# A change to a kernel

A Trainium2 kernel in raw Bass. Each change is traced through the code before it is run; then its result is given, and at the end why.

## The inputs

From the reference program:

~~~python
kernel_name = 'mk_xattn_ffn_d2_seqx_r8_b44a02'
~~~

The reference program's inputs, by name, type and shape:

~~~text
x: float32 [64, 64, 128]
ctx_1024: float32 [64, 64, 128]
mask_1x1xSxS2_ik0: int32 [1, 1, 64, 64]
mask_BxSxS2_ik1: int32 [64, 64, 64]
L0_xattn_w_q: float32 [128, 128]
L0_xattn_w_k: float32 [128, 128]
L0_xattn_w_v: float32 [128, 128]
L0_xattn_w_o: float32 [128, 128]
L0_ffn_w_router: float32 [8, 128]
L0_ffn_w1: float32 [128, 2048]
L0_ffn_w2: float32 [2048, 128]
L1_xattn_wq_kernel: float32 [128, 128]
L1_xattn_wq_bias: float32 [128]
L1_xattn_wk_kernel: float32 [128, 128]
L1_xattn_wk_bias: float32 [128]
L1_xattn_wv_kernel: float32 [128, 128]
L1_xattn_wv_bias: float32 [128]
L1_xattn_wo_kernel: float32 [128, 128]
L1_xattn_wo_bias: float32 [128]
L1_ffn_router_w: float32 [8, 128]
L1_ffn_w1: float32 [8, 128, 512]
L1_ffn_w2: float32 [8, 512, 128]
~~~

## The kernel

This version passes the check below. Parts that the changes do not touch are left out, as marked.

~~~python
import numpy as np
import concourse.bass as bass
from concourse import mybir
from contextlib import ExitStack
F32, F16, BF16 = mybir.dt.float32, mybir.dt.float16, mybir.dt.bfloat16
I32, U32 = mybir.dt.int32, mybir.dt.uint32
ALU, ACT, AX = mybir.AluOpType, mybir.ActivationFunctionType, mybir.AxisListType
B, S, D, H = 64, 64, 128, 16
HD = D // H
P = 128
T = B * S
NT = T // P
SB = 4
ST_TOK = SB * S
STEPS = B // SB
PAIRS = SB // 2
G = 4
HPG = H // G
HP = H // 2
STACK = 4
E = 8
# ... lines 22 to 25 left out
ROW = D + 2
# ... lines 27 to 35 left out
        self.sem, self.per = sem, per
    def after(self, n, k=None):
        return n * self.per + (self.per if k is None else k)
def build(nc, a, out):
    ctx = ExitStack()
    with ctx:
# ... lines 42 to 47 left out
        def signal(name, per=1):
            return Signal(sem(name), per)
# ... lines 50 to 53 left out
        rows = [sb(f"rows{p}", [P, PAIRS, ROW]) for p in range(2)]
        token2 = sb("token2", [P, NT])
# ... lines 56 to 65 left out
        ident_b = cstb[:, 0:P]
# ... lines 67 to 72 left out
        wk = [[sb(f"wk{l}{s}", [P, D], F16) for s in range(2)] for l in range(2)]
        wv = [[sb(f"wv{l}{s}", [P, D], F16) for s in range(2)] for l in range(2)]
        wo = [[sb(f"wo{l}{s}", [P, D], F16) for s in range(2)] for l in range(2)]
        wr = [[sb(f"wr{l}{s}", [P, E], F16) for s in range(2)] for l in range(2)]
        w1 = [[sb(f"w1{l}{s}", [P, E * FF[l]], F16) for s in range(2)] for l in range(2)]
        w2 = [[sb(f"w2{l}{s}", [P, E * FT[l] * D], F16) for s in range(2)] for l in range(2)]
# ... lines 79 to 85 left out
        bias3 = sb("bias3", [3, 3, D], BF16)
# ... lines 87 to 99 left out
        xn = sb("xn", [P, 2, D])
        xn2 = sb("xn2", [P, 2, D])
# ... lines 102 to 111 left out
        nmax = sb("nmax", [P, PAIRS, H])
        nm1 = sb("nm1", [P, PAIRS, H])
        nm3 = sb("nm3", [P, PAIRS, 3, H], BF16)
        nmt = sb("nmt", [3 * H, ST_TOK], BF16)
        p_f = sb("p_f", [P, HP, ST_TOK])
        attn_f = kbd[0][:, :, :, :, :].rearrange("p g b h t -> p (g b h t)").bitcast(F32)[:, 0:8 * D].rearrange("p (n d) -> p n d", d=D)
        cst_f = kbd[1][:, :, :, :, :].rearrange("p g b h t -> p (g b h t)").bitcast(F32)[:, 0:(5 + HP) * P]
        p_rows = p_f[0:3, :, :].rearrange("p h t -> p (h t)").rearrange("p (n d) -> p n d", d=D)
        bias_row, brow_t = p_rows[:, 0:4], p_rows[:, 4:8]
        brow_parts = [p_rows[:, 8:12], p_rows[:, 12:16], p_rows[:, 8:12]]
        p_hi = sb("p_hi", [P, HP, ST_TOK], F16)
        p_lo = sb("p_lo", [P, HP, ST_TOK], F16)
        rden = sb("rden", [P, PAIRS, H])
        o = sb("o", [P, PAIRS, D])
# ... lines 126 to 132 left out
        chosen_f = sb("chosen_f", [P, PAIRS, 2])
        onehot = sb("onehot", [P, PAIRS, 2, E], BF16)
        run = sb("run", [P, E])
        slot_all = sb("slot_all", [P, PAIRS, E])
        slot_one = sb("slot_one", [P, PAIRS, 2, E])
        slot_f = sb("slot_f", [P, PAIRS, 2])
        slot_u = [sb(f"slot_u{p}", [P, PAIRS, 2], U32) for p in range(2)]
# ... lines 140 to 145 left out
        tcmp, tadd = (p_f[:, :, :].rearrange("p h t -> p (h t)")[:, c:c + SLOT_TILES * E].rearrange("p (i e) -> p i e", e=E)
# ... lines 147 to 155 left out
        hf = [p_f[:, 2 * p:2 * p + 2, :].rearrange("p h t -> p (h t)") for p in range(2)]
        h_hi = [p_hi[:, 2 * p:2 * p + 2, :].rearrange("p h t -> p (h t)") for p in range(2)]
        h_lo = [p_lo[:, 2 * p:2 * p + 2, :].rearrange("p h t -> p (h t)") for p in range(2)]
        ys = [p_f[:, 4 + p // 2, (p % 2) * D:(p % 2 + 1) * D] for p in range(FU)]
        dst = sb("dst", [P, FU], U32)
        YT, YB = 4, 3
        yb = [stage[:, p * 2 * YT * D:(p + 1) * 2 * YT * D].rearrange("p (t k d) -> p t k d", k=2, d=D) for p in range(YB)]
        fill = sb("fill", [P, ROW])[:, :]
        W01 = ctx.enter_context(nc.psum_tensor("W01", [P, 1024], F32))
        W = [W01[:, 0:512], W01[:, 512:1024], ps("W2"), ps("W3")]
        SC = [ps(f"SC{i}") for i in range(2)]
        SCT = [ps(f"SCT{i}") for i in range(2)]
# ... lines 168 to 176 left out
        ln1 = signal("ln1", 7)
        rs1 = signal("rs1")
# ... lines 179 to 191 left out
        vl = signal("vl", 2)
        s_mm = signal("s_mm", 4)
        mx = signal("mx", 4)
        nms = signal("nms", 4)
        nt_mm = signal("nt_mm")
        nt_ev = signal("nt_ev")
        st_mm = signal("st_mm", 4)
        ex = signal("ex", 8)
        pl = signal("pl", 4)
        pv_mm = signal("pv_mm")
        pvn = signal("pvn", 4)
        ot_mm = signal("ot_mm")
        ot_hi = signal("ot_hi")
        ot_lo = signal("ot_lo")
        oo_mm = signal("oo_mm")
# ... lines 207 to 214 stand in the diff
        slotted = signal("slotted")
        scattered = signal("scattered", 16 * 2 * PAIRS)
        rt_mm = signal("rt_mm")
        rt_hi = signal("rt_hi")
        rt_lo = signal("rt_lo")
        lg_mm = signal("lg_mm")
        top = signal("top", 4)
        rr_dve = sem("rr_dve")
# ... lines 223 to 257 left out
        def wait_step(eng, sig, l, j, k=None):
            if isinstance(j, int):
                j = min(j, STEPS - 1)
                if l * STEPS + j < 0:
                    return
            eng.wait_ge(sig.sem, sig.after(l * STEPS + j, k))
        def apart(eng):
            eng.sem_inc(passed, 1)
# ... lines 266 to 277 left out
        def in_range(j):
            return not isinstance(j, int) or 0 <= j < STEPS
# ... lines 280 to 282 left out
        def prologue_sync(sp):
# ... lines 284 to 290 left out
            sp.dma_start(stage[:, 2048:4096].rearrange("p (k d) -> p k d", d=D), w_dram[0, "w2"]).then_inc(ld_ffw[1], 16)
# ... lines 292 to 294 left out
            sp.dma_start(stage[:, :].rearrange("p (k d) -> p k d", d=D), w_dram[1, "w2"]).then_inc(ld_ffw[3], 16)
# ... lines 296 to 467 left out
        def between_pool(pool, i):
            if i in (0, STEPS - 1):
# ... lines 470 to 472 left out
                nc.gpsimd.partition_all_reduce(amax[:, cols], amax[:, cols], P, bass.bass_isa.ReduceOp.absmax).then_inc(pre_pool, 1)
        def between_act(act, i):
            n = {2: 0, 3: 1, STEPS + 1: 2, STEPS + 2: 3}.get(i)
            if n is not None:
                w, l, col, src = FFW[n]
                act.wait_ge(pre_dve, mark["ffw_scale", l])
                nc.scalar.activation(w[l][0][:, :], src, ACT.Copy, scale=scl[:, col[l]:col[l] + 1]).then_inc(pre_act, 1)
# ... lines 480 to 483 left out
        def mask1_pe(pe):
            pe.wait_ge(pre_dve, mark["biasn1"])
            for u in range(NT // 8):
                if u >= 2:
                    pe.wait_ge(pre_act, HI_DONE + 4 + u - 1)
                for t in range(8):
                    last = nc.tensor.transpose(W[2 + u % 2][0:S, t * S:(t + 1) * S].bitcast(BF16), biasn1[:, 8 * u + t, :], ident_b)
                last.then_inc(pre_pe, 1)
            pe.wait_ge(pre_act, HI_DONE + 4 + NT // 8)
        def mask1_act(act):
            for u in range(NT // 8):
                act.wait_ge(pre_pe, NT // 4 + 2 + u)
                nc.scalar.activation(biast1[:, u * 1024:(u + 1) * 1024], W[2 + u % 2][0:S, :].bitcast(BF16), ACT.Copy).then_inc(pre_act, 1)
        def prologue_pool(pool):
            absmax = bass.bass_isa.ReduceOp.absmax
            pool.wait_ge(pre_dve, mark["amax"])
            nc.gpsimd.partition_all_reduce(amax[:, :], amax[:, :], P, absmax).then_inc(pre_pool, 1)
        def prologue_act(act):
            c = Chain(act, pre_act)
            act.wait_ge(pre_dve, mark["scales"])
            for u in range(NT // 4):
                act.wait_ge(pre_pe, u + 1)
                c(nc.scalar.activation(ctx_hi[:, u * 512:(u + 1) * 512], W[u % 4][:, :], ACT.Copy, scale=scl[:, CTX:CTX + 1]))
            for w, l, m, col in ATTN_W:
                hi, src = dst_src(w, l, 0, m)
                c(nc.scalar.activation(hi, src, ACT.Copy, scale=scl[:, col[l]:col[l] + 1]))
            for l in range(2):
                c(nc.scalar.activation(wr[l][0][:, :], rt_f[:, l, :], ACT.Copy, scale=scl[:, WR[l]:WR[l] + 1]))
            act.wait_ge(pre_pe, NT // 4 + 1)
            c(nc.scalar.activation(biast0[:, :], W[0][0:S, 0:S // 2].bitcast(BF16), ACT.Copy))
            mark["pre_act"] = c.n
            c.wait()
        def prologue_pe(pe):
            pe.wait_ge(ld["ctx"], 16)
            pe.wait_ge(ld["cst"], 32)
            for u in range(NT // 4):
                if u >= 4:
                    pe.wait_ge(pre_dve, mark["ctx_lo", u - 4])
                for t in range(4):
                    last = nc.tensor.transpose(W[u % 4][:, t * P:(t + 1) * P], ctx_nat[:, 4 * u + t, :], ident)
                last.then_inc(pre_pe, 1)
            pe.wait_ge(pre_dve, mark["biasn0"])
            nc.tensor.transpose(W[0][0:S, 0:S // 2].bitcast(BF16), biasn0[0:S, :], ident_b[0:S, 0:S]).then_inc(pre_pe, 1)
            pe.wait_ge(pre_act, mark["pre_act"])
            pe.wait_ge(pre_dve, mark["pre_dve"])
        def tok(j):
            return j * ST_TOK, j * PAIRS
        LOGITS = slice(ST_TOK, ST_TOK + PAIRS * E)
        RANKS = slice(LOGITS.stop, LOGITS.stop + (PAIRS + 1) * E)
        def attn_pe(pe, l):
            def scores(j, p, u):
# ... lines 535 to 542 left out
                msk = biasn0[:, :] if l == 0 else biasn1[:, j * PAIRS + pair, :]
                nc.tensor.matmul(bank[:, :].rearrange("p (h k) -> p h k", k=S), ident_b,
                                 msk.unsqueeze(1).to_broadcast([P, 8, S]), start=True, stop=True)
                for gl in range(2):
                    g = 2 * hf_ + gl
                    for b2 in range(2):
                        b = 2 * pair + b2
                        last = nc.tensor.matmul(
# ... lines 551 to 553 left out
                last.then_inc(s_mm.sem, 1)
            def transposed_scores(j, p, u):
                bank = SCT[u % 2]
                if u >= 2:
                    wait_step(pe, ex, l, j, 2 * (u - 1))
                else:
                    wait_step(pe, ex, l, j - 1, 2 * (u + 3))
                if u == 0:
                    wait_step(pe, nt_ev, l, j)
                if l == 0:
                    msk = biast0[:, :].unsqueeze(1).to_broadcast([S, 2 * SB, S])
                    o_ = bank[:, :].rearrange("p (r q) -> p r q", q=S)
                else:
                    msk = biast1[:, bass.ds(j * ST_TOK, ST_TOK)].unsqueeze(1).to_broadcast([S, 2, ST_TOK])
                    o_ = bank[:, :].rearrange("p (r q) -> p r q", r=2)
                apart(pe)
                nc.tensor.matmul(o_, dup_b, msk, start=True, stop=True)
                for v in range(2):
                    hp = 2 * u + v
                    g, hh = hp // 2, hp % 2
                    for b in range(SB):
                        nc.tensor.matmul(bank[:, v * ST_TOK + b * S:v * ST_TOK + (b + 1) * S],
                                         kbd[p][:, g, b, 2 * hh:2 * hh + 2].rearrange("p h k -> p (h k)"),
                                         kq[p][:, g, ST_TOK + b * S:ST_TOK + (b + 1) * S], start=False, stop=True,
                                         skip_group_check=True)
                    last = nc.tensor.matmul(bank[:, v * ST_TOK:(v + 1) * ST_TOK], sel_b[:, hp, :], nmt[:, :],
                                            start=False, stop=True, skip_group_check=True)
                last.then_inc(st_mm.sem, 1)
            def weigh(j, p):
                wait_step(pe, pl, l, j)
                wait_step(pe, vl, l, j + 1)
                wait_step(pe, nt_ev, l, j + 1)
                wait_step(pe, rt_lo, l, j - 2)
                for pair in range(PAIRS):
                    for hp in range(HP):
                        o_ = W[pair][:, 0:288].rearrange("p (b w) -> p b w", b=2)[:, :, hp * 18:(hp + 1) * 18]
                        q_ = slice(pair * P, (pair + 1) * P)
                        ph, plo = p_hi[:, hp, q_], p_lo[:, hp, q_]
                        vh_, vl_ = (v_[p][:, 2 * pair:2 * pair + 2, hp].rearrange("p b a c -> p b (a c)") for v_ in (v_hi, v_lo))
                        nc.tensor.matmul(o_, ph, vh_, start=True, stop=False)
                        nc.tensor.matmul(o_, ph, vl_, start=False, stop=False)
                        last = nc.tensor.matmul(o_, plo, vh_, start=False, stop=True)
                last.then_inc(pv_mm.sem, 1)
            def transposes(bank, src, sig, n=2):
                for t in range(n):
                    last = nc.tensor.transpose(bank[:, t * P:(t + 1) * P], src(t), ident)
                last.then_inc(sig.sem, 1)
            def proj(out_, pairs_):
                for k, (lhs, rhs) in enumerate(pairs_):
                    last = nc.tensor.matmul(out_, lhs, rhs, start=(k == 0), stop=(k == len(pairs_) - 1))
                return last
            ones3 = ones_b[0:3, :].unsqueeze(1).to_broadcast([3, 2, P])
            def keys_queries(j):
                c_hi, c_lo = ctx_hi[:, bass.ds(j * ST_TOK, ST_TOK)], ctx_lo[:, bass.ds(j * ST_TOK, ST_TOK)]
                for w, o0, r_hi_, r_lo_, bi in ((wk, 0, c_hi, c_lo, 1), (wq, ST_TOK, x_hi[:, :], x_lo[:, :], 0)):
                    w_hi, w_lo = w[l][0][:, :], w[l][1][:, :]
                    last = proj(W[2][:, o0:o0 + ST_TOK], [(w_hi, r_hi_), (w_hi, r_lo_), (w_lo, r_hi_)])
                    if l == 1:
                        last = nc.tensor.matmul(W[2][:, o0:o0 + ST_TOK].rearrange("p (a b) -> p a b", a=2),
                                                bias3[:, bi, :], ones3, start=False, stop=True, skip_group_check=True)
                last.then_inc(kq_mm.sem, 1)
            def stack(j, g):
                if g == 0:
                    wait_step(pe, kq_lo, l, j)
                if g >= 2:
                    wait_step(pe, sk_ev, l, j, g - 1)
                elif g == 1:
                    wait_step(pe, xr, l, j - 3)
                    wait_step(pe, top, l, j - 4)
                    wait_step(pe, ranked, l, j - 5, 2)
                for w in range(2):
                    o_ = W[2 + g % 2][:, w * ST_TOK:(w + 1) * ST_TOK]
                    last = proj(o_, [(pick[:, 2 * w + s_, g].rearrange("p k x -> p (k x)"), nat[:, s_, w * ST_TOK:(w + 1) * ST_TOK])
                                     for s_ in range(2)])
                last.then_inc(sk_mm.sem, 1)
# ... lines 629 to 662 stand in the diff
                    for b in range(SB):
# ... lines 664 to 671 stand in the diff
                    transposes(W[2], lambda t: xn[:, t, :], xt_mm)
                if in_range(i):
                    scores(i, p, 0)
                    scores(i, p, 1)
                if in_range(i - 1):
                    transposed_scores(i - 1, q, 3)
                if in_range(i):
                    scores(i, p, 2)
                if in_range(i):
                    wait_step(pe, sk_ev, l, i)
                else:
                    wait_step(pe, xr, l, i - 3)
                    wait_step(pe, top, l, i - 4)
                    wait_step(pe, ranked, l, i - 5, 2)
                if in_range(i - 4):
                    wait_step(pe, hot, l, i - 4)
                    for t, parts in enumerate(([(upper_b, 0)], [(upper_b, 1), (ones_b, 0)], [(ones_b, 0), (ones_b, 1)])):
                        last = proj(W[3][:, RANKS.start + t * E:RANKS.start + (t + 1) * E],
                                    [(m_, onehot[:, t2, k, :]) for m_, t2 in parts for k in range(2)])
                    last.then_inc(rank_mm.sem, 1)
                if in_range(i - 3):
                    wait_step(pe, rt_lo, l, i - 3)
                    for t in range(2):
                        h_, l_ = r_hi[:, t * P:(t + 1) * P], r_lo[:, t * P:(t + 1) * P]
                        last = proj(W[3][:, LOGITS.start + t * E:LOGITS.start + (t + 1) * E], [(h_, wr[l][0][:, :]), (h_, wr[l][1][:, :]), (l_, wr[l][0][:, :])])
                    last.then_inc(lg_mm.sem, 1)
                if in_range(i - 2):
                    wait_step(pe, ot_lo, l, i - 2)
                    for t in range(2):
                        h_, l_ = o_hi[:, t * P:(t + 1) * P], o_lo[:, t * P:(t + 1) * P]
                        last = proj(W[3][:, t * D:(t + 1) * D], [(h_, wo[l][0][:, :]), (h_, wo[l][1][:, :]), (l_, wo[l][0][:, :])])
                        if l == 1:
                            last = nc.tensor.matmul(W[3][:, t * D:(t + 1) * D], ones_b[0:3, :], bias3[:, 2, :], start=False, stop=True,
                                                    skip_group_check=True)
                    last.then_inc(oo_mm.sem, 1)
                if in_range(i):
                    scores(i, p, 3)
# ... lines 709 to 714 stand in the diff
            keys_queries(0)
            steps(pe, body)
        def attn_act(act, l):
            def exponentials(j, g):
                wait_step(act, st_mm, l, j, g + 1)
                if g == 0:
                    wait_step(act, pv_mm, l, j - 1)
                wait_step(act, pl, l, j - 1, g + 1)
                src = SCT[g % 2][:, :].rearrange("p (h q) -> p h q", h=2)
                nc.scalar.activation(p_f[:, 2 * g:2 * g + 2, :], src, ACT.Exp, scale=der[:, l, ESC:ESC + 1]).then_inc(ex.sem, 1)
                nc.scalar.activation(p_hi[:, 2 * g:2 * g + 2, :], src, ACT.Exp, scale=der[:, l, ESC:ESC + 1]).then_inc(ex.sem, 1)
            def stack(j, p, g):
                wait_step(act, sk_mm, l, j, g + 1)
                if g == 0:
                    wait_step(act, st_mm, l, j - 2)
                nc.scalar.activation(kq[p][:, g, :], W[2 + g % 2][:, :], ACT.Copy).then_inc(sk_ev.sem, 1)
            def last_head(j, p, g):
                wait_step(act, sk_ev, l, j, g + 2)
                nc.scalar.activation(kbd[p][:, g:g + 2, :, 3, :], kq[p][:, g:g + 2, 0:ST_TOK].rearrange("p g (b k) -> p g b k", k=S), ACT.Copy,
                                     scale=headmask[:, 3:4]).then_inc(kb_a.sem, 1)
            def context_twice(j):
                wait_step(act, v_mm, l, j - 1)
                for cd, c_ in ((cd_hi, ctx_hi), (cd_lo, ctx_lo)):
                    src = c_[:, bass.ds(j * ST_TOK, ST_TOK)].rearrange("p (b k) -> p b k", k=S)
                    nc.scalar.activation(cd[:, :, :, :], src.unsqueeze(2).to_broadcast([P, SB, 2, S]), ACT.Copy).then_inc(cdup.sem, 1)
            def keys_queries(j):
                wait_step(act, kq_mm, l, j)
                wait_step(act, sk_mm, l, j - 1)
                nc.scalar.activation(nat[:, 0, :], W[2][:, :], ACT.Copy, scale=DOWN).then_inc(kq_hi.sem, 1)
            def x_halves(j):
                wait_step(act, xt_mm, l, j)
# ... lines 746 to 778 stand in the diff
                    x_halves(i + 1)
                if in_range(i):
                    wait_step(act, v_mm, l, i)
                    wait_step(act, pv_mm, l, i - 2)
                    for h2 in range(2):
                        hs = slice(h2 * S, (h2 + 1) * S)
                        src = W[0][hs, :].rearrange("p (b h a c) -> p (b h) a c", b=SB, a=2, c=HD)[:, :, h2, :]
                        nc.scalar.activation(v_hi[p][hs].rearrange("p b h a c -> p (b h) a c")[:, :, h2, 0:HD], src, ACT.Copy,
                                             scale=DOWN).then_inc(vh.sem, 1)
                if in_range(i - 1):
# ... lines 789 to 796 stand in the diff
                apart(dve)
                for t in range(2):
                    nc.vector.bn_stats(stat[:, which, t, :], src(t)).then_inc(sig.sem, 1)
                for t in range(2):
                    dve.wait_ge(sig.sem, sig.after(l * STEPS + j, t + 1))
                    apart(dve)
                    nc.vector.bn_aggr(mv[:, which, t, :], stat[:, which, t, :]).then_inc(sig.sem, 1)
                dve.wait_ge(sig.sem, sig.after(l * STEPS + j, 4))
                nc.vector.tensor_scalar(ve[:, which, :], mv[:, which, :, 1], 1e-5, None, ALU.add).then_inc(sig.sem, 1)
            def norm(sig, rsig, which, src, dst_, l_, j):
                wait_step(dve, rsig, l, j)
                for t in range(2):
                    nc.vector.tensor_scalar(dst_(t), src(t), mv[:, which, t, 0:1], rs[:, which, t:t + 1],
                                            ALU.subtract, ALU.mult).then_inc(sig.sem, 1)
            def ln1_stats(j):
                stats(ln1, 0, lambda t: x[:, j * PAIRS + t, :], l, j)
            def ln1_norm(j):
                wait_step(dve, xt_mm, l, j - 1)
                norm(ln1, rs1, 0, lambda t: x[:, j * PAIRS + t, :], lambda t: xn[:, t, :], l, j)
            def lo_of(out_, in0, s_, in1, sig, op0=ALU.mult):
                nc.vector.scalar_tensor_tensor(out=out_, in0=in0, scalar=s_, in1=in1, op0=op0, op1=ALU.subtract).then_inc(sig.sem, 1)
# ... lines 818 to 830 left out
            def sums(j):
                wait_step(dve, pv_mm, l, j)
                for b2 in range(2):
                    nc.vector.reciprocal(rden[rows_of[b2], :, :], num[b2][:, :, :, HD]).then_inc(pvn.sem, 1)
            def outputs(j, b2):
# ... lines 836 to 838 left out
                nc.vector.tensor_tensor(o[rows_of[b2], :, :].rearrange("p r (h c) -> p r h c", c=HD), num[b2][:, :, :, 0:HD],
                                        rden[rows_of[b2], :, :].unsqueeze(3).to_broadcast([S, PAIRS, H, HD]), ALU.mult).then_inc(pvn.sem, 1)
            rk = W[3][:, RANKS].rearrange("p (t e) -> p t e", e=E)
            num = [W01[b2 * S:(b2 + 1) * S, :].rearrange("p (r w) -> p r w", r=PAIRS)[:, :, b2 * 144:(b2 + 1) * 144]
# ... lines 843 to 847 left out
            def body(i, p):
                if in_range(i - 3):
                    j = i - 3
                    wait_step(dve, rt_mm, l, j - 1)
                    wait_step(dve, kept, l, j - 1)
                    norm(ln2, rs2, 1, lambda t: x[:, j * PAIRS + t, :], lambda t: xn2[:, t, :], l, j)
                if in_range(i + 1):
                    ln1_stats(i + 1)
                if in_range(i - 2):
                    wait_step(dve, ot_hi, l, i - 2)
                    lo_of(o_lo[:, :], W[0][:, 0:ST_TOK], bv_col[:, l:l + 1], o_hi[:, :], ot_lo, ALU.add)
                if in_range(i):
                    heads_apart(i, p, 0)
                if in_range(i - 4):
                    wait_step(dve, chosen, l, i - 4)
                    wait_step(dve, rank_mm, l, i - 5)
                    nc.vector.tensor_tensor(onehot[:, :, :, :].rearrange("p t k e -> p (t k) e"),
                                            iota8.unsqueeze(1).to_broadcast([P, 2 * PAIRS, E]),
                                            chosen_f[:, :, :].rearrange("p t k -> p (t k)").unsqueeze(2).to_broadcast([P, 2 * PAIRS, E]),
# ... lines 867 to 879 left out
                if in_range(i):
                    wait_step(dve, vh, l, i)
                    for h2 in range(2):
# ... lines 883 to 885 left out
                        lo_of(lo, src, DOWN, hi, vl)
                if in_range(i):
# ... lines 888 to 891 left out
                    wait_step(dve, nt_mm, l, j - 1)
                    nc.vector.tensor_copy(nm3[:, :, 0, :], nmax[:, :, :]).then_inc(nms.sem, 1)
                    wait_step(dve, nms, l, j, 1)
                    nc.vector.tensor_tensor(nm1[:, :, :], nmax[:, :, :], nm3[:, :, 0, :], ALU.subtract).then_inc(nms.sem, 1)
                    wait_step(dve, nms, l, j, 2)
                    nc.vector.tensor_copy(nm3[:, :, 1, :], nm1[:, :, :]).then_inc(nms.sem, 1)
                    wait_step(dve, nms, l, j, 3)
                    nc.vector.tensor_tensor(nm3[:, :, 2, :], nm1[:, :, :], nm3[:, :, 1, :], ALU.subtract).then_inc(nms.sem, 1)
                if in_range(i + 1):
                    keys_queries(i + 1)
                if in_range(i - 2):
                    j = i - 2
                    wait_step(dve, oo_mm, l, j)
                    xj = x[:, bass.ds(j * PAIRS, 2), :].rearrange("p t d -> p (t d)")
                    nc.vector.scalar_tensor_tensor(out=xj, in0=W[3][:, 0:ST_TOK], scalar=der[:, l, OSC:OSC + 1], in1=xj,
                                                   op0=ALU.mult, op1=ALU.add).then_inc(xr.sem, 1)
                    wait_step(dve, xr, l, j)
                    stats(ln2, 1, lambda t: x[:, j * PAIRS + t, :], l, j)
                if in_range(i - 3):
                    j = i - 3
                    wait_step(dve, lg_mm, l, j)
                    wait_step(dve, oo_mm, l, i - 2)
                    wait_step(dve, chosen, l, j - 1)
                    for t in range(2):
                        apart(dve)
                        nc.vector.max(top8[:, t, :], W[3][:, LOGITS.start + t * E:LOGITS.start + (t + 1) * E]).then_inc(top.sem, 1)
                    for t in range(2):
                        wait_step(dve, top, l, j, t + 1)
                        apart(dve)
                        nc.vector.max_index(top8i[:, t, :], top8[:, t, :], W[3][:, LOGITS.start + t * E:LOGITS.start + (t + 1) * E]).then_inc(top.sem, 1)
                if in_range(i - 4):
                    j = i - 4
                    wait_step(dve, rank_mm, l, j)
                    if in_range(i - 2):
                        wait_step(dve, oo_mm, l, i - 2)
                    elif in_range(i - 3):
                        wait_step(dve, lg_mm, l, i - 3)
                    wait_step(dve, ranked, l, j - 1)
                    nc.vector.tensor_tensor(slot_all[:, :, :], rk[:, 0:PAIRS, :], run[:, :].unsqueeze(1).to_broadcast([P, PAIRS, E]),
                                            ALU.add).then_inc(ranked.sem, 1)
                if in_range(i - 1):
                    sums(i - 1)
                if in_range(i - 4):
                    j = i - 4
                    wait_step(dve, ranked, l, j, 1)
                    nc.vector.tensor_tensor(run[:, :], run[:, :], rk[:, PAIRS, :], ALU.add).then_inc(ranked.sem, 1)
                    wait_step(dve, slotted, l, j - 1)
                    nc.vector.tensor_tensor(slot_one[:, :, :, :], onehot[:, :, :, :], slot_all[:, :, :].unsqueeze(2).to_broadcast([P, PAIRS, 2, E]),
                                            ALU.mult).then_inc(ranked.sem, 1)
                if in_range(i - 1):
                    outputs(i - 1, 0)
                if in_range(i - 4):
                    wait_step(dve, ranked, l, i - 4, 3)
                    nc.vector.tensor_reduce(slot_f[:, :, :].rearrange("p t k -> p (t k)"), slot_one[:, :, :, :].rearrange("p t k e -> p (t k) e"),
# ... lines 946 to 951 stand in the diff
            nc.vector.tensor_copy(run[:, :], base8).then_inc(run_set, 1)
            dve.wait_ge(run_set, l + 1)
            if l:
                dve.wait_ge(comb, 1)
            ln1_stats(0)
            ln1_norm(0)
            if l:
                dve.wait_ge(comb, NCH)
            x_halves(0)
            keys_queries(0)
            steps(dve, body, (lambda i: between_dve(dve, pre, i)) if l == 0 else None)
        def attn_pool(pool, l):
            def power(which, lsig, rsig, j):
# ... lines 965 to 996 stand in the diff
                    j = i - 3
                    wait_step(pool, top, l, j)
                    wait_step(pool, hot, l, j - 1)
                    apart(pool)
                    nc.gpsimd.tensor_copy(chosen_f[:, :, :], top8i[:, :, 0:2]).then_inc(chosen.sem, 1)
                    nc.gpsimd.tensor_copy(lg8[:, bass.ds(j * PAIRS, 2), :], top8[:, :, :]).then_inc(chosen.sem, 1)
                    wait_step(pool, chosen, l, j, 1)
# ... lines 1004 to 1013 stand in the diff
            def step(ins):
                c(ins)
                c.wait()
            ve_ = nc.vector
            bc = lambda v: v.to_broadcast([P, NT, E])
            step(ve_.tensor_tensor(cnt[:, 0, :], run[:, :], base8, ALU.subtract))
            step(ve_.tensor_copy(run_i[:, :], run[:, :]))
            mark["route_counts", l] = c.n
            step(ve_.tensor_scalar(cnt_i[:, :], cnt[:, 0, :], P - 1.0, None, ALU.add))
            step(ve_.tensor_scalar(cnt_i[:, :], cnt_i[:, :], 7, None, ALU.arith_shift_right))
            step(ve_.tensor_copy(cnt[:, 1, :], cnt_i[:, :]))
            for r_, s_ in enumerate((1, 2, 4)):
                a_, b_ = cnt[:, 1 + r_, :], cnt[:, 2 + r_, :]
                step(ve_.tensor_copy(b_[:, 0:s_], a_[:, 0:s_]))
                step(ve_.tensor_tensor(b_[:, s_:], a_[:, s_:], a_[:, 0:E - s_], ALU.add))
            incl = cnt[:, 4, :]
            step(ve_.tensor_scalar(cnt[:, 5, :], cnt[:, 1, :], -float(P), float(CAP), ALU.mult, ALU.add))
            step(ve_.tensor_tensor(tcmp, iotat.unsqueeze(2).to_broadcast([P, SLOT_TILES, E]),
                                   incl.unsqueeze(1).to_broadcast([P, SLOT_TILES, E]), ALU.is_ge))
            step(ve_.tensor_reduce(texp[:, :], tcmp[:, :, 0:E - 1], AX.X, ALU.add))
            step(ve_.tensor_copy(texp_i[:, :], texp[:, :]))
            step(ve_.tensor_tensor(tadd, tcmp, cnt[:, 5, :].unsqueeze(1).to_broadcast([P, SLOT_TILES, E]), ALU.mult))
            step(ve_.tensor_reduce(first[:, :], tadd, AX.X, ALU.add))
            step(ve_.scalar_tensor_tensor(out=first[:, :], in0=iotat, scalar=float(P), in1=first[:, :], op0=ALU.mult, op1=ALU.add))
# ... lines 1038 to 1042 left out
            wait_step(dve, chosen, l, STEPS - 1)
            step(ve_.tensor_tensor(ra, lg8[:, :, :], bc(lg8[:, :, 0:1]), ALU.subtract))
            mark["route_exp", l] = c.n
            dve.wait_ge(rr_act, l + 1)
            step(ve_.tensor_reduce(rsm[:, 0, :], rb, AX.X, ALU.add))
            step(ve_.tensor_tensor(rsm[:, 1, :], rb[:, :, 0], rb[:, :, 1], ALU.add))
            if l == 1:
                step(ve_.scalar_tensor_tensor(out=rsm[:, 1, :], in0=rsm[:, 0, :], scalar=1e-9, in1=rsm[:, 1, :], op0=ALU.mult, op1=ALU.add))
# ... lines 1051 to 1058 left out
        def tiles(eng, body, before=None):
# ... lines 1060 to 1079 left out
        def expert_sync(sp, l, row_regs):
            sp.wait_ge(rr_dve, mark["route_counts", l])
            sp.load(row_regs, run_i[0:1, :])
            for e in range(E):
                row = sp.snap(row_regs[e], min_val=e * CAP, max_val=e * CAP + T)
                sp.dma_start(slots_dram[l][bass.ds(row, P), :], fill).then_inc(spared, 16)
            sp.wait_ge(rr_dve, mark["route_texp", l])
            wait_step(sp, scattered, l, STEPS - 1)
# ... lines 1088 to 1090 left out
            def load_rows(i):
                if isinstance(i, int) and i == SLOT_TILES:
                    return
                sp.load(row_regs, first_i[0:1, bass.ds(i, FU)])
                for k in range(FU):
                    row[k] = sp.snap(row_regs[k], min_val=0, max_val=SPARE_TILE)
            def body(i, u):
# ... lines 1098 to 1101 left out
                sp.dma_start(xs[u][:, :], slots_dram[l][bass.ds(row[u], P), :]).then_inc(xs_ld[u], 16)
# ... lines 1103 to 1106 left out
        def expert_pe(pe, l, expert_regs):
# ... lines 1108 to 1113 left out
            def load_experts(i):
                lo = 0 if isinstance(i, int) and i == 0 else -LAG_D
                hi = 0 if isinstance(i, int) and i == SLOT_TILES else FU
                pe.load(expert_regs[lo + LAG_D:hi + LAG_D], texp_i[0:1, bass.ds(i + lo, hi - lo)])
                for k in range(lo, hi):
                    expert[k] = pe.snap(expert_regs[k + LAG_D], min_val=0, max_val=E - 1)
            def body(i, u):
                p, q = u % 2, 1 - u % 2
                if in_tiles(i):
                    pe.wait_ge(xs_ld[u], (i // FU + 1 + l * (SLOT_TILES // FU)) * 16)
                    nc.tensor.transpose(W[p][:, 0:P], xs[u][:, 0:D], ident).then_inc(f_mm.sem, 1)
                if in_tiles(i - 1):
# ... lines 1126 to 1128 left out
                    for h in range(ft):
                        whi, wlo = (w1[l][s][:, bass.ds(e * n1 + h * P, P)] for s in range(2))
                        for k, (lh, r) in enumerate(((whi, xs_hi[q]), (whi, xs_lo[q]), (wlo, xs_hi[q]))):
                            last = nc.tensor.matmul(SC[q][:, h * P:(h + 1) * P], lh, r[:, :], start=(k == 0), stop=(k == 2))
                    last.then_inc(fu_mm.sem, 1)
                if in_tiles(i - LAG_D):
# ... lines 1135 to 1139 left out
                    for h in range(ft):
                        vhi, vlo = (w2[l][s][:, bass.ds(e * (ft * D) + h * D, D)] for s in range(2))
                        hh, hl = h_hi[p][:, h * P:(h + 1) * P], h_lo[p][:, h * P:(h + 1) * P]
                        for k, (lh, r) in enumerate(((hh, vhi), (hl, vhi), (hh, vlo))):
                            last = nc.tensor.matmul(SCT[p][:, 0:D], lh, r, start=(h == 0 and k == 0), stop=(h == ft - 1 and k == 2))
                    last.then_inc(fd_mm.sem, 1)
            tiles(pe, body, load_experts)
        def expert_act(act, l):
# ... lines 1148 to 1151 left out
            def body(i, u):
# ... lines 1153 to 1158 left out
                if in_tiles(i - LAG_Y):
# ... lines 1160 to 1162 left out
                    nc.scalar.activation(ys[v], SCT[q][:, 0:D], ACT.Copy, scale=der[:, l, YSC:YSC + 1]).then_inc(fy.sem, 1)
                if in_tiles(i):
                    wt(act, f_mm, l, i)
                    wt(act, fu_mm, l, i, back=2)
                    nc.scalar.activation(xs_hi[p][:, :], W[p][:, 0:P], ACT.Copy, scale=LN_UP).then_inc(fx_hi.sem, 1)
            tiles(act, body)
        def expert_dve(dve, l):
# ... lines 1170 to 1174 left out
            def body(i, u):
# ... lines 1176 to 1181 left out
                if in_tiles(i):
                    dve.wait_ge(xs_ld[u], (i // FU + 1 + l * (SLOT_TILES // FU)) * 16)
                    wait_sent(dve, l, i, u)
                    nc.vector.scalar_tensor_tensor(out=dst[:, u:u + 1], in0=xs[u][:, D + 1:D + 2], scalar=texp[:, bass.ds(i, 1)],
                                                   in1=xs[u][:, D:D + 1], op0=ALU.not_equal, op1=ALU.add).then_inc(fdst.sem, 1)
                if in_tiles(i - LAG_H):
                    j = i - LAG_H
                    wt(dve, fh_hi, l, j)
                    nc.vector.scalar_tensor_tensor(out=h_lo[q][:, 0:FF[l]], in0=hf[q][:, 0:FF[l]], scalar=der[:, l, HS:HS + 1],
                                                   in1=h_hi[q][:, 0:FF[l]], op0=ALU.mult, op1=ALU.subtract).then_inc(fh_lo.sem, 1)
                if in_tiles(i):
                    wt(dve, fx_hi, l, i)
                    wt(dve, fu_mm, l, i, back=2)
                    nc.vector.scalar_tensor_tensor(out=xs_lo[p][:, :], in0=W[p][:, 0:P], scalar=LN_UP, in1=xs_hi[p][:, :],
                                                   op0=ALU.mult, op1=ALU.subtract).then_inc(fx_lo.sem, 1)
# ... lines 1197 to 1216 left out
        def combine_dve(dve, l):
            for m in range(l * NCH, (l + 1) * NCH):
                dve.wait_ge(y_ld[m % YB], 16 * (m // YB + 1))
                for t in range(YT):
                    n = (m - l * NCH) * YT + t
                    nc.vector.scalar_tensor_tensor(out=x[:, n, :], in0=yb[m % YB][:, t, 0, :], scalar=gate[:, 0, n:n + 1],
                                                   in1=x[:, n, :], op0=ALU.mult, op1=ALU.add).then_inc(added1, 1)
        def combine_act(act, l):
            act.wait_ge(rr_dve, mark["route_gate", l])
            for m in range(l * NCH, (l + 1) * NCH):
                act.wait_ge(y_ld[m % YB], 16 * (m // YB + 1))
                for t in range(YT):
                    n = (m - l * NCH) * YT + t
                    y2 = yb[m % YB][:, t, 1, :]
                    nc.scalar.activation(y2, y2, ACT.Copy, scale=gate[:, 1, n:n + 1]).then_inc(weighed2, 1)
        def combine_pool(pool, l):
            for m in range(l * NCH, (l + 1) * NCH):
# ... lines 1234 to 1236 left out
                nc.gpsimd.tensor_tensor(x[:, n:n + YT, :], x[:, n:n + YT, :], yb[m % YB][:, :, 1, :], ALU.add).then_inc(comb, 1)
        block = ctx.enter_context(nc.Block())
        @block.vector
        def _(dve):
# ... lines 1241 to 1243 left out
            for l in range(2):
                attn_dve(dve, l, pre)
                wait_step(dve, ranked, l, STEPS - 1)
# ... lines 1247 to 1342 left out
~~~

## The check

Each version is built for the chip and then run in the instruction-level simulator with its race detector on. The run must end, and the outputs must be finite and agree with the reference within bounds. A version can fail by a data race, a semaphore race, a deadlock, NaN or inf, wrong values, a read of memory that it has not written, or a refusal by the build. The simulator fills memory that was never written with NaN and refuses most reads of bytes that still belong to an earlier tile. The race detector takes semaphore waits and drains, with what follows from them, as order. Queue order serves between TensorE's matmuls and transposes, except in the row-tile case below; on another engine it does not order a compute instruction's write after an earlier compute instruction's read, whatever the distance. It also counts as data races, when nothing orders them, two engines on one PSUM bank and 32-partition quadrant, reads included; two matmuls from different row tiles of one tiling mode into one bank and quadrant; and two Pool instructions in which different Q7 cores both read or both write the same 16 partitions, the cores being counted from each operand's start partition. A wait on an engine's compute instruction covers its earlier compute instructions. Most reads of SBUF or PSUM bytes last written under another tensor's name are refused, padding included.

## Change 1, to the kernel above

~~~diff
--- before.py
+++ after.py
@@ -207,8 +207,8 @@
         xr = signal("xr")
         ln2 = signal("ln2", 7)
         rs2 = signal("rs2")
-        kept = signal("kept", 2)
-        chosen = signal("chosen", 3)
+        kept = signal("kept")
+        chosen = signal("chosen", 4)
         hot = signal("hot")
         rank_mm = signal("rank_mm")
         ranked = signal("ranked", 4)
@@ -629,34 +629,28 @@
             def body(i, p):
                 q = 1 - p
                 if in_range(i - 1):
-                    wait_step(pe, nms, l, i - 1)
-                    wait_step(pe, vl, l, i - 1)
-                    apart(pe)
-                    for t in range(2):
-                        last = nc.tensor.transpose(W[0][0:3 * H, t * S:(t + 1) * S].bitcast(BF16),
-                                                   nm3[:, t].rearrange("p s h -> p (s h)"), ident_b)
-                    last.then_inc(nt_mm.sem, 1)
-                if in_range(i - 2):
-                    weigh(i - 2, p)
-                if in_range(i - 1):
                     transposed_scores(i - 1, q, 0)
                 if in_range(i):
                     stack(i, 0)
                     stack(i, 1)
                 if in_range(i - 2):
+                    weigh(i - 2, p)
+                if in_range(i):
+                    stack(i, 2)
+                    stack(i, 3)
+                if in_range(i - 1):
+                    transposed_scores(i - 1, q, 1)
+                if in_range(i - 2):
                     wait_step(pe, pvn, l, i - 2)
                     transposes(W[0], lambda t: o[:, t, :], ot_mm)
-                if in_range(i - 1):
-                    transposed_scores(i - 1, q, 1)
                 if in_range(i - 3):
                     wait_step(pe, ln2, l, i - 3)
                     wait_step(pe, pvn, l, i - 2)
                     if not in_range(i - 2):
                         wait_step(pe, rt_lo, l, i - 4)
                     transposes(W[1], lambda t: xn2[:, t, :], rt_mm)
-                if in_range(i):
-                    stack(i, 2)
-                    stack(i, 3)
+                if in_range(i - 1):
+                    transposed_scores(i - 1, q, 2)
                 if in_range(i):
                     wait_step(pe, ot_lo, l, i - 2)
                     wait_step(pe, cdup, l, i)
@@ -664,8 +658,6 @@
                         c_hi, c_lo = (c_[:, b].rearrange("p r k -> p (r k)") for c_ in (cd_hi, cd_lo))
                         last = proj(W[0][:, b * D:(b + 1) * D], [(c_hi, wv[l][0][:, :]), (c_hi, wv[l][1][:, :]), (c_lo, wv[l][0][:, :])])
                     last.then_inc(v_mm.sem, 1)
-                if in_range(i - 1):
-                    transposed_scores(i - 1, q, 2)
                 if in_range(i + 1):
                     wait_step(pe, ln1, l, i + 1)
                     wait_step(pe, sk_ev, l, i, 3)
@@ -709,6 +701,14 @@
                 if in_range(i + 1):
                     wait_step(pe, xt_lo, l, i + 1)
                     keys_queries(i + 1)
+                if in_range(i):
+                    wait_step(pe, nms, l, i)
+                    wait_step(pe, vl, l, i)
+                    apart(pe)
+                    for t in range(2):
+                        last = nc.tensor.transpose(W[0][0:3 * H, t * S:(t + 1) * S].bitcast(BF16),
+                                                   nm3[:, t].rearrange("p s h -> p (s h)"), ident_b)
+                    last.then_inc(nt_mm.sem, 1)
             wait_step(pe, ln1, l, 0)
             transposes(W[2], lambda t: xn[:, t, :], xt_mm)
             wait_step(pe, xt_lo, l, 0)
@@ -746,33 +746,27 @@
                 wait_step(act, kq_mm, l, j - 1)
                 nc.scalar.activation(x_hi[:, :], W[2][:, 0:ST_TOK], ACT.Copy, scale=LN_UP).then_inc(xt_hi.sem, 1)
             def body(i, p):
-                if in_range(i - 1):
-                    wait_step(act, nt_mm, l, i - 1)
-                    wait_step(act, st_mm, l, i - 2)
-                    nc.scalar.activation(nmt[:, :], W[0][0:3 * H, 0:P].bitcast(BF16), ACT.Copy).then_inc(nt_ev.sem, 1)
-                if in_range(i):
-                    context_twice(i)
+                if in_range(i):
+                    stack(i, p, 0)
+                    stack(i, p, 1)
                 if in_range(i - 1):
                     exponentials(i - 1, 0)
                 if in_range(i):
-                    stack(i, p, 0)
-                    stack(i, p, 1)
+                    last_head(i, p, 0)
+                    stack(i, p, 2)
+                    stack(i, p, 3)
                 if in_range(i - 2):
                     wait_step(act, ot_mm, l, i - 2)
                     wait_step(act, oo_mm, l, i - 3)
                     nc.scalar.activation(o_hi[:, :], W[0][:, 0:ST_TOK], ACT.Identity, bias=bv_col[:, l:l + 1]).then_inc(ot_hi.sem, 1)
                 if in_range(i):
-                    last_head(i, p, 0)
+                    last_head(i, p, 2)
                 if in_range(i - 1):
                     exponentials(i - 1, 1)
                 if in_range(i - 3):
                     wait_step(act, rt_mm, l, i - 3)
                     wait_step(act, lg_mm, l, i - 4)
                     nc.scalar.activation(r_hi[:, :], W[1][:, 0:ST_TOK], ACT.Copy, scale=LN_UP).then_inc(rt_hi.sem, 1)
-                if in_range(i):
-                    stack(i, p, 2)
-                    stack(i, p, 3)
-                    last_head(i, p, 2)
                 if in_range(i - 1):
                     exponentials(i - 1, 2)
                 if in_range(i + 1):
@@ -789,8 +783,15 @@
                     exponentials(i - 1, 3)
                 if in_range(i + 1):
                     keys_queries(i + 1)
+                if in_range(i):
+                    wait_step(act, nt_mm, l, i)
+                    wait_step(act, st_mm, l, i - 1)
+                    nc.scalar.activation(nmt[:, :], W[0][0:3 * H, 0:P].bitcast(BF16), ACT.Copy).then_inc(nt_ev.sem, 1)
+                if in_range(i + 1):
+                    context_twice(i + 1)
             x_halves(0)
             keys_queries(0)
+            context_twice(0)
             steps(act, body, (lambda i: between_act(act, i)) if l == 0 else None)
         def attn_dve(dve, l, pre):
             def stats(sig, which, src, l_, j):
@@ -946,6 +947,10 @@
                                             AX.X, ALU.add).then_inc(ranked.sem, 1)
                 if in_range(i - 1):
                     outputs(i - 1, 1)
+                if in_range(i - 3):
+                    wait_step(dve, ln2, l, i - 3)
+                    wait_step(dve, scattered, l, i - 5)
+                    nc.vector.tensor_copy(rows[1 - p][:, :, 0:D], xn2[:, :, :]).then_inc(kept.sem, 1)
             if l:
                 wait_step(dve, ranked, 0, STEPS - 1)
                 dve.wait_ge(rr_dve, mark["route_texp", 0])
@@ -965,32 +970,35 @@
                 wait_step(pool, lsig, l, j, 5)
                 nc.gpsimd.tensor_tensor(rs[:, which, :], ve[:, which, :], half[:, :], ALU.pow).then_inc(rsig.sem, 1)
             def body(i, p):
-                if in_range(i + 1):
-                    power(0, ln1, rs1, i + 1)
                 def send(t):
                     for k in range(2):
                         pool.indirect_dma_start(slots_dram[l], bass.IndirectOffsetOnAxis(ap=slot_u[1 - p][:, t, k:k + 1], axis=0),
                                                 rows[1 - p][:, t, :], None).then_inc(scattered.sem, 16)
-                for u in range(4):
-                    if in_range(i - 1):
-                        j = i - 1
-                        if u == 0:
-                            wait_step(pool, pv_mm, l, j - 1)
-                        wait_step(pool, ex, l, j, 2 * u + 2)
-                        nc.gpsimd.tensor_tensor(p_lo[:, 2 * u:2 * u + 2, :], p_f[:, 2 * u:2 * u + 2, :],
-                                                p_hi[:, 2 * u:2 * u + 2, :], ALU.subtract).then_inc(pl.sem, 1)
-                    if u == 0 and in_range(i - 5):
-                        j = i - 5
-                        wait_step(pool, ranked, l, j)
-                        apart(pool)
-                        nc.gpsimd.tensor_copy(slot_u[1 - p][:, :, :], slot_f[:, :, :]).then_inc(slotted.sem, 1)
-                        wait_step(pool, kept, l, j)
-                        wait_step(pool, chosen, l, j)
-                        wait_step(pool, slotted, l, j)
-                        apart(pool)
-                        send(0)
-                    if u == 1 and in_range(i - 5):
-                        send(1)
+                def low(j, u):
+                    if u == 0:
+                        wait_step(pool, pv_mm, l, j - 1)
+                    wait_step(pool, ex, l, j, 2 * u + 2)
+                    nc.gpsimd.tensor_tensor(p_lo[:, 2 * u:2 * u + 2, :], p_f[:, 2 * u:2 * u + 2, :],
+                                            p_hi[:, 2 * u:2 * u + 2, :], ALU.subtract).then_inc(pl.sem, 1)
+                if in_range(i - 5):
+                    j = i - 5
+                    wait_step(pool, ranked, l, j)
+                    apart(pool)
+                    nc.gpsimd.tensor_copy(slot_u[1 - p][:, :, :], slot_f[:, :, :]).then_inc(slotted.sem, 1)
+                    wait_step(pool, kept, l, j)
+                    wait_step(pool, chosen, l, j)
+                    wait_step(pool, slotted, l, j)
+                    apart(pool)
+                    send(0)
+                if in_range(i + 1):
+                    power(0, ln1, rs1, i + 1)
+                if in_range(i - 1):
+                    low(i - 1, 0)
+                if in_range(i - 5):
+                    send(1)
+                if in_range(i - 1):
+                    for u in range(1, 4):
+                        low(i - 1, u)
                 if in_range(i - 2):
                     power(1, ln2, rs2, i - 2)
                 if in_range(i - 3):
@@ -1004,10 +1012,7 @@
                     wait_step(pool, scattered, l, j - 2)
                     apart(pool)
                     nc.gpsimd.tensor_copy(rows[1 - p][:, :, D + 1], chosen_f[:, :, 0]).then_inc(chosen.sem, 1)
-                    wait_step(pool, ln2, l, j)
-                    apart(pool)
-                    nc.gpsimd.tensor_copy(rows[1 - p][:, :, 0:D], xn2[:, :, :]).then_inc(kept.sem, 1)
-                    nc.gpsimd.tensor_copy(rows[1 - p][:, :, D], token2[:, bass.ds(j * PAIRS, PAIRS)]).then_inc(kept.sem, 1)
+                    nc.gpsimd.tensor_copy(rows[1 - p][:, :, D], token2[:, bass.ds(j * PAIRS, PAIRS)]).then_inc(chosen.sem, 1)
             power(0, ln1, rs1, 0)
             steps(pool, body, (lambda i: between_pool(pool, i)) if l == 0 else None)
         def route_dve(dve, l, c, pre):
~~~

### Trace

1. The hunks, in order.
- Signals: `kept` goes from 2 to 1 increment per step, `chosen` from 3 to 4.
- PE `body`, first part: the `nm3` transposes (into `W[0]`, incrementing `nt_mm`) leave the front. `weigh(i - 2)` (into `W[0]`, `W[1]`, incrementing `pv_mm`) moves from before `transposed_scores(i - 1, q, 0)` to after `stack(i, 0)` and `stack(i, 1)`. `stack(i, 2)` and `stack(i, 3)` come earlier, and `transposed_scores` 1 and 2 shift.
- PE `body`, end: the `nm3` transposes for step `i` are added, with waits on `nms` and `vl` of `i`.
- ACT `body`: the `nmt` copy moves to the end of the body for step `i`. `context_twice` is one step ahead, with `context_twice(0)` before the loop. The stacks, exponentials and `last_head` are reordered.
- DVE `body`, end: a new `tensor_copy` from `xn2` into `rows[1 - p][:, :, 0:D]`, incrementing `kept`.
- Pool `body`: slot copy and `send(0)` come first, then `power(0, ...)`, `low`, `send(1)`. The `xn2` copy is gone, and the `token2` copy now increments `chosen`.

2. Signal counts. `chosen` on Pool: `chosen_f` copy, `lg8` copy, column `D + 1` and column `D`, which is four. `kept`: one DVE copy, which is one. A wait without `k` asks for the full count, so `wait_step(pool, kept, l, j)` and `wait_step(pool, chosen, l, j)` still cover all of `rows`. The partial wait `wait_step(pool, chosen, l, j, 1)` still means the `chosen_f` copy. The counts agree.

3. `W[0]` and the moved transposes. Does the `nm3` transpose at the end of trip i overwrite the unread v product? It waits `vl` of i. The DVE `vl` work follows its wait on `vh` of i, and both engines' reads of `W[0]` are then finished. Next trip, `weigh(i - 2)` waits `nt_ev` at `j + 1 = i - 1`, which is the ACT read of that transpose. `nm3` is rewritten only after `wait_step(dve, nt_mm, l, j - 1)`. `nmt` is rewritten after `st_mm` of i-1. Those lines close the region.

4. The new DVE copy. `xn2` is its source; `wait_step(dve, ln2, l, i - 3)` orders the norm before it. The next norm waits `kept` of j-1, which protects `xn2`. The destination `rows[1 - p]` was last sent at step i-5, and `wait_step(dve, scattered, l, i - 5)` waits for the full count. Pool's columns D and D + 1 are other bytes. The operand is legal: SBUF to SBUF.

5. `context_twice(i + 1)` at the end of ACT trip i waits `v_mm` of i, issued earlier in PE trip i, before the end transposes. `context_twice(0)` has a negative index on its wait in layer 0 and runs through. PE's `cdup` wait at i is then met from the previous trip.

6. What does PE now need before it can issue `weigh(i - 2)`? In front of it stand `transposed_scores(i - 1, q, 0)`, `stack(i, 0)` and `stack(i, 1)`. The last has, for `g == 1`:
`wait_step(pe, xr, l, j - 3)`, `wait_step(pe, top, l, j - 4)`, `wait_step(pe, ranked, l, j - 5, 2)`.
So PE trip i cannot reach `weigh(i - 2)`, hence cannot increment `pv_mm` for i-2, before `ranked` of step i-5 has two increments.

7. Who gives the second increment of `ranked` for step i-5? In DVE `body(i')` with j = i' - 4, the first is `slot_all` and the second is `nc.vector.tensor_tensor(run[:, :], run[:, :], rk[:, PAIRS, :], ALU.add).then_inc(ranked.sem, 1)`. Step i-5 therefore belongs to DVE trip i' = i - 1. Between the two increments stands:
`if in_range(i - 1): sums(i - 1)`
and in trip i-1 that is `sums(i - 2)`, whose first line is `wait_step(dve, pv_mm, l, j)` with j = i - 2. The DVE queue is strict FIFO in the Trainium skill's PSUM page, so the `run` add cannot pass this wait.

8. Numbers for layer 0.
- PE trips 0 to 4: `ranked` index j-5 is negative, so `wait_step` returns at `if l * STEPS + j < 0`. `weigh(0)` is issued in trip 2, `weigh(1)` in trip 3, `weigh(2)` in trip 4, so `pv_mm` reaches 3.
- DVE trip 4: `in_range(i - 4)` holds with j = 0. After `slot_all`, `ranked` = 1. Then `sums(3)` waits `pv_mm` >= 4.
- PE trip 5: `stack(5, 0)`, then `stack(5, 1)` waits `ranked` >= 0*4 + 2 = 2. Only behind it is `weigh(3)`, which would bring `pv_mm` to 4.
PE waits for DVE and DVE waits for PE.

9. Could another increment release either side? The printed `ranked` increments are the four DVE ones in this trip order, and the only printed `pv_mm` increment is in `weigh`. TensorE keeps its matmuls in program order, and its sequencer stops at the wait. Before the change, `weigh(i - 2)` stood in front of `stack(i, 1)`: in trip 5 it would raise `pv_mm` to 4 first, `sums(3)` and the `run` add would follow, and the stack wait would then be met. The reorder is what closes the cycle.

10. Remaining place: Pool trip 5 starts with `wait_step(pool, ranked, l, j)` for j = 0, needing `ranked` >= 4. That also hangs behind DVE trip 4, so Pool stalls with them. ACT trip 5 runs `stack(5, p, 0)`, then waits `sk_mm` for the second stack, which PE never issues. Neither engine can break the loop.

11. Does anything fail earlier? Steps 2 to 5 found the new accesses ordered during trips 0 to 4, and no operand is newly illegal. `steps` is not printed, but any in-order loop of these bodies meets trip 5. The cycle is independent of timing, so a deadlock is forecast at PE trip 5 in layer 0, between `ranked` and `pv_mm`.

Verdict before the run: it deadlocks (chance of passing: 3 in 100).

### Result

The version deadlocked.

~~~text
DeadlockException: Deadlock detected!
simulate(): machine quiescent with 18 timeline(s) still parked — deadlock:
  Core 0: DVE waits for PE, PE waits for DVE.
  The program has branches, so an instruction said to be still to come may never run.
  Core 0: DVE is stuck at I-648 (Reciprocal, kernel.py:835): pv_mm (Sem142) is 3 and must be >= 4. PE I-7926 (Matmult, kernel.py:595) would add 1, but comes 53 instructions after I-7871, where P
~~~

## Trying a fix

Steps 6 to 8 found this cycle: DVE I-648 is the reciprocal of `sums(3)`, with `pv_mm` at 3 of 4; PE I-7926 ends `weigh(3)`, behind I-7871, where the message is cut. The repair must raise `ranked` twice before `sums` waits, keeping the new PE order.

~~~diff
--- before.py
+++ after.py
@@ -931,10 +931,12 @@
                     nc.vector.tensor_tensor(slot_all[:, :, :], rk[:, 0:PAIRS, :], run[:, :].unsqueeze(1).to_broadcast([P, PAIRS, E]),
                                             ALU.add).then_inc(ranked.sem, 1)
+                if in_range(i - 4):
+                    j = i - 4
+                    wait_step(dve, ranked, l, j, 1)
+                    nc.vector.tensor_tensor(run[:, :], run[:, :], rk[:, PAIRS, :], ALU.add).then_inc(ranked.sem, 1)
                 if in_range(i - 1):
                     sums(i - 1)
                 if in_range(i - 4):
                     j = i - 4
-                    wait_step(dve, ranked, l, j, 1)
-                    nc.vector.tensor_tensor(run[:, :], run[:, :], rk[:, PAIRS, :], ALU.add).then_inc(ranked.sem, 1)
                     wait_step(dve, slotted, l, j - 1)
                     nc.vector.tensor_tensor(slot_one[:, :, :, :], onehot[:, :, :, :], slot_all[:, :, :].unsqueeze(2).to_broadcast([P, PAIRS, 2, E]),
~~~

DVE trip 4 now performs the `run` add before `sums(3)`, so `ranked` reaches 2, PE trip 5 passes `stack(5, 1)` and `weigh(3)` raises `pv_mm` to 4. Counts and the order inside `ranked` stay as they were, and `wait_step(dve, ranked, l, j, 1)` still guards `run`. The remaining risk is a race or second cycle hidden behind the first, perhaps through left-out lines; the printed waits for `pvn`, `scattered`, `kept` and `nt_ev` all point to earlier work. Chance of passing: 82 in 100.

The patched version passed the check.

The pass confirms that, with the `run` add ahead of `sums(i - 1)`, the cycle is gone and no second fault shows in the check; it does not cover a chip, where the patched version was not run. The patch cures the fault and keeps the new PE order. It gives up the reciprocals between `slot_all` and the `run` add. Putting `weigh(i - 2)` back before `stack(i, 1)` would, by the printed lines, also break the cycle, at the cost of part of the change (not run).

## Why change 1 failed

The deciding rule is that each engine's waits block what follows in its stream, so two streams deadlock when each holds, behind its own wait, the increment that the other needs. The Trainium skill's hang page lists an unsatisfiable set of semaphore waits as a cause of hangs, so a chip would hang too (not run). Before the change, `weigh(i - 2)` stood ahead of the stacks and protected these lines.

The trace in hindsight. The cause is the one forecast. Steps 6 to 8 decided it: the `ranked` wait in front of `weigh`, `sums` between the two `ranked` increments, and the counts for trips 4 and 5. The failing run does not print the PE wait; the pass of the patched version, which moves only the `run` add and its wait ahead of `sums`, bears it out. Step 3 rests in part on left-out lines: the DVE source read before `vl`, and the `j` in the `nt_mm` wait, are not printed. Step 11 rests on the unprinted `steps`, and the first run bears it out. The orderings of steps 2 to 5 beyond trip 4 were untested by the failing run; with them the patched version passed.

To carry over. When a block that raises a semaphore is moved behind another wait on its engine, find the instruction that meets that wait and check whether a wait for the moved semaphore stands before it on its own queue, or is reached from there through the waits of other engines. A wait for part of a step's increments needs the exact position of that increment.
